# A change to a kernel

A Trainium2 kernel in raw Bass. Each change is traced through the code before it is run; then its result is given, and at the end why.

## The inputs

The reference program's inputs, by name, type and shape:

~~~text
x: float32 [32, 128, 128]
ctx_1024: float32 [32, 128, 128]
mask_Bx1xSxS2_ff0: float32 [32, 1, 128, 128]
mask_Bx1xSxS2_ik1: int32 [32, 1, 128, 128]
L0_xattn_wo_w: float32 [128, 128]
L0_xattn_wo_b: float32 [128]
L0_ffn_Wr: float32 [128, 8]
L0_ffn_br: float32 [8]
L0_ffn_W1: float32 [8, 128, 512]
L0_ffn_b1: float32 [8, 512]
L0_ffn_W2: float32 [8, 512, 128]
L0_ffn_b2: float32 [8, 128]
L1_xattn_wq: float32 [128, 128]
L1_xattn_wk: float32 [128, 128]
L1_xattn_wv: float32 [128, 128]
L1_xattn_wo: float32 [128, 128]
L1_xattn_bq: float32 [128]
L1_xattn_bk: float32 [128]
L1_xattn_bv: float32 [128]
L1_xattn_bo: float32 [128]
L1_ffn_clip_x: float32 [1]
L1_ffn_clip_down: float32 [1]
L1_ffn_w_gate: float32 [352, 128]
L1_ffn_w_up: float32 [352, 128]
L1_ffn_w_down: float32 [128, 352]
L2_xattn_Wq: float32 [128, 128]
L2_xattn_bq: float32 [128]
L2_xattn_Wk: float32 [128, 128]
L2_xattn_bk: float32 [128]
L2_xattn_Wv: float32 [128, 128]
L2_xattn_bv: float32 [128]
L2_xattn_Wo: float32 [128, 128]
L2_xattn_bo: float32 [128]
L2_ffn_slot_init: float32 [64, 128]
L2_ffn_slot_scale: float32 [64, 1]
L2_ffn_w1: float32 [64, 256]
L2_ffn_b1: float32 [64]
L2_ffn_w2: float32 [64, 64]
L2_ffn_b2: float32 [64]
L2_ffn_gru_wih: float32 [384, 128]
L2_ffn_gru_whh: float32 [384, 128]
L2_ffn_gru_bih: float32 [384]
L2_ffn_gru_bhh: float32 [384]
L2_ffn_wv: float32 [128, 128]
L2_ffn_bv: float32 [128]
L2_ffn_wo: float32 [128, 128]
L2_ffn_bo: float32 [128]
L2_ffn_tau: float32 [1]
L3_xattn_Wq: float32 [128, 1024]
L3_xattn_Wkv: float32 [128, 2048]
L3_xattn_Wout: float32 [1024, 128]
L3_xattn_bout: float32 [128]
L3_ffn_sw1: float32 [128, 256]
L3_ffn_sw2: float32 [128, 256]
L3_ffn_sw3: float32 [256, 128]
L3_ffn_ew1: float32 [8, 128, 256]
L3_ffn_ew2: float32 [8, 128, 256]
L3_ffn_ew3: float32 [8, 256, 128]
L3_ffn_rw: float32 [128, 8]
L3_ffn_rb: float32 [8]
~~~

## The kernel

This version passes the check below. Parts that the changes do not touch are left out, as marked.

~~~python
from contextlib import ExitStack
import concourse.bass as bass
import numpy as np
from concourse import mybir
F32 = mybir.dt.float32
BF16 = mybir.dt.bfloat16
F16 = mybir.dt.float16
I32 = mybir.dt.int32
ALU = mybir.AluOpType
ACT = mybir.ActivationFunctionType
AX = mybir.AxisListType.X
RMAX = bass.bass_isa.ReduceOp.max
P = 128
B, S, D = 32, 128, 128
G = 4
NG = B // G
T = G * S
H = 16
DH = D // H
DH3 = 64
IC3 = H * DH3 // P
BLK = 8
NU = G * H // BLK
# ... lines 24 to 29 left out
NC1 = len(CH1)
SLOTS, TOPS, HR = 64, 8, 64
EPS = 1e-5
MAGIC = 1.5 * 2.0 ** 23
QMAX = 127.0
NEG = -1.0e30
W_COLS = [("ident", 128), ("wo0", 128), ("wr0", E0), ("b2_0", 128),
# ... lines 37 to 41 left out
R_COLS = [("br0", E0), ("wo_b0", D), ("bv1", D), ("bo1", D), ("bv2", D), ("bo2", D), ("b2s", SLOTS),
          ("bih", 3 * D), ("bhh", 3 * D), ("bvs", D), ("bos", D), ("bout3", D), ("rb3", E3),
          ("clip_x", 1), ("clip_down", 1), ("tau", 1)]
def places(cols):
    at, out = 0, {}
    for name, n in cols:
        out[name] = (at, n)
        at += n
    return out, at
W_AT, W_N = places(W_COLS)
R_AT, R_N = places(R_COLS)
NT = 2 * T // P + E0 - 1
NQ = (NT + 3) // 4
PB = 2 * G
NP = NG // 2
NT0 = 2 * PB * S // P + E0 - 1
NQ0 = (NT0 + 3) // 4
NWS = 4
WT0 = 2 * HID0 + C0
TURN = NWS * WT0
TURN_BACK = TURN + NT0 * D
BACK = TURN_BACK + 12 * D
CONST = BACK + 2 * G * D
RANK_CONST = P + 24 + 8
GATE_T = CONST + RANK_CONST
INDEX = GATE_T + T
# ... lines 68 to 70 left out
SHARED = 4 * IC3 * D
# ... lines 72 to 77 left out
def build(nc, x_d, ctx_d, ctxT_d, mask0_d, mask1_d, w_d, r_d, rank_d, we0_d, we3_d, big3_d, wg_d, wu_d, wd_d, out_d):
    with ExitStack() as stack:
        def sb(name, shape, dt=F32):
            return stack.enter_context(nc.sbuf_tensor(name, shape, dt))
        def sem(name):
            return stack.enter_context(nc.semaphore(name))
# ... lines 84 to 96 left out
        half = sb("half", [P, G])
# ... lines 98 to 139 left out
        ps = stack.enter_context(nc.psum_tensor("ps", [P, 8, 512], F32))
        def W(name, p=P):
            a, n = W_AT[name]
            return w[0:p, a:a + n]
        def R(name):
            a, n = R_AT[name]
            return rows[:, a:a + n]
        def row_bcast(name, n):
            return R(name).unsqueeze(1).to_broadcast([P, n, R_AT[name][1]])
        def tiles(k, n=D):
            return ps[:, k, 0:G * n].rearrange("p (b n) -> p b n", b=G)
        ident = W("ident")
# ... lines 152 to 159 left out
        xs_d = [nc.dram_tensor(f"sorted_in_{g}", (NT0 * P, D), F32).ap() for g in range(NP)]
        ys_d = [nc.dram_tensor(f"sorted_out_{g}", (NT0 * P, D), F32).ap() for g in range(NP)]
        class Sorting:
            def __init__(self, const, index, batches, tiles):
                self.batches, self.tiles = batches, tiles
                self.fillable = batches * S // P
                self.tri = big[:, const:const + P]
                self.iota = big[0:1, const + P:const + P + tiles]
                self.fills = big[:, const + P + 24:const + P + 24 + self.fillable]
                self.idx = big[:, index:index + 2 * batches].bitcast(I32)
                self.gab = big[:, index + 2 * batches:index + 4 * batches]
                self.tile_e = big[0:1, index + 4 * batches:index + 4 * batches + tiles].bitcast(I32)
# ... lines 172 to 179 left out
        h_d = [nc.dram_tensor(f"hidden_{g}", (P, NC1, T), F32).ap() for g in range(NG)]
# ... lines 181 to 195 left out
        def isem(name):
            s = sem(name)
            counted.append(s)
            return s
# ... lines 200 to 239 left out
        def attention_sems(n, names):
            return {name: isem(f"{name}_{n}") for name in names}
# ... lines 242 to 256 left out
        def linker(v, semaphore):
            count = [0]
            def link(m):
                count[0] += 1
                m.then_inc(semaphore, 1)
                v.wait_ge(semaphore, count[0])
            return link
        def layernorm_stats_dve(v, f, n, x_number):
            if x_number:
                v.wait_ge(f.x_ready, x_number)
            for b in range(G):
                m = v.bn_stats(f.st[:, b, :], f.x[:, b, :])
            m.then_inc(f.ln_stats, 1)
            v.wait_ge(f.ln_stats, n)
            for b in range(G):
                m = v.bn_aggr(f.mv[:, b, :], f.st[:, b, :])
            m.then_inc(f.ln_mean, 1)
            v.wait_ge(f.ln_mean, n)
            v.tensor_scalar(f.ve[:, :], f.mv[:, :, 1], EPS, None, ALU.add).then_inc(f.ln_var, 1)
        def layernorm_pool(g, f, n):
            g.wait_ge(f.ln_var, n)
            g.tensor_tensor(f.rs[:, :], f.ve[:, :], half[:, :], ALU.pow).then_inc(f.ln_rstd, 1)
        def layernorm_apply_dve(v, f, n):
            v.wait_ge(f.ln_rstd, n)
            for b in range(G):
                m = v.tensor_scalar(f.y[:, b, :], f.x[:, b, :], f.mv[:, b, 0:1], f.rs[:, b:b + 1], ALU.subtract,
                                    ALU.mult)
            m.then_inc(f.y_ready, 1)
        def router_pe(pe, wr, bank, rows_T):
            for b in range(G):
                m = pe.matmul(ps[:, bank, b * E0:(b + 1) * E0], rows_T[:, b * S:(b + 1) * S], wr, start=True, stop=True)
            m.then_inc(moe["logits"], 1)
        def router_dve(v, link, bias, sel, bank=7, n=1):
# ... lines 290 to 307 left out
        def router_gates_dve(v, link, sel, gate, n=1):
            v.wait_ge(moe["gate_exp"], n)
            link(v.tensor_tensor(gate, gate, sel, ALU.mult))
            link(v.tensor_reduce(gs[:, G:2 * G], gate, AX, ALU.add))
            link(v.reciprocal(gs[:, 2 * G:3 * G], gs[:, G:2 * G]))
            v.tensor_tensor(gate, gate, gs[:, 2 * G:3 * G].unsqueeze(2).to_broadcast([P, G, E0]),
                            ALU.mult).then_inc(moe["gates"], 1)
            v.wait_ge(moe["gates"], n)
        def router_act(a, gate, n=1):
            a.wait_ge(moe["shifted"], n)
            a.activation(gate, lg[:, :, :], ACT.Exp).then_inc(moe["gate_exp"], 1)
        def sorted_order(tiles):
            order = []
            for t in range(tiles + 2):
                if t < tiles and t % 4 == 0:
                    order.insert(max(0, len(order) - 2), ("turn", t // 4))
                if t < tiles:
                    order.append(("hidden", t))
                if t >= 2:
                    order.append(("output", t - 2))
                    if (t - 2) % 4 == 3 or t - 2 == tiles - 1:
                        order.append(("back", (t - 2) // 4))
            return order
        def quad(q, tiles=NT):
            return 4 * q, min(4 * q + 4, tiles)
        def rank_pe(pe, sort, picked, bank, n_sel):
            n = sort.batches
            pe.wait_ge(moe["sel"], n_sel)
            pe.matmul(ps[:, bank, 0:(n + 1) * E0], sort.tri, picked.rearrange("p b e -> p (b e)"), start=True, stop=False)
            for b in range(n):
                m = pe.matmul(ps[:, bank, (b + 1) * E0:(n + 1) * E0].rearrange("p (b e) -> p b e", e=E0), ones[:, :],
                              picked[:, b:b + 1, :].to_broadcast([P, n - b, E0]), start=False, stop=(b == n - 1))
            m.then_inc(moe["rank"], 1)
# ... lines 341 to 379 left out
        with nc.Block() as block:
# ... lines 381 to 395 left out
            def _(g):
                g.memset(ones[:, :], 1.0)
                g.memset(half[:, :], -0.5)
                g.memset(hmax[:, :], 0.0)
                g.memset(va[:, :, :, :], 0.0).then_inc(setup_g, 1)
                g.wait_ge(setup_g, 1)
                g.memset(h_all[:, 13:15, :].rearrange("p a t -> p (a t)")[:, 0:G * H * (DH + 1)]
                         .rearrange("p (n d) -> p n d", d=DH + 1)[:, :, DH:DH + 1], 1.0)
                g.memset(va[:, :, :, DH:DH + 1], 1.0).then_inc(setup_g, 1)
            @block.vector
            def _(v):
# ... lines 407 to 411 left out
                v.wait_ge(small_loaded, 16 * n_small)
                v.tensor_copy(identb[:, :], ident).then_inc(w_rounded, 1)
                for t in range(7):
                    m, n = (P, FF1) if t == 6 else (CH1[t % 3][1], D)
# ... lines 416 to 430 left out
                    else:
                        for c, (at, mc) in enumerate(CH1):
                            v.tensor_copy(wdq[0:mc, c, :], pw[0:mc, c * P:(c + 1) * P])
                v.tensor_scalar(hT[:, 7, 0:P], ident, sc[:, 0:1], None, ALU.mult).then_inc(diag_ready, 1)
                v.wait_ge(scales_psum, 1)
                v.tensor_copy(dscB[:, :], ps[:, 7, 0:P])
# ... lines 437 to 473 left out
            def _(a):
                a.wait_ge(small_loaded, 16 * n_small)
                a.activation(sc[:, 6:7], R("clip_x"), ACT.Sigmoid)
                a.activation(sc[:, 7:8], R("clip_down"), ACT.Sigmoid)
        first, last = counted[0].num, counted[-1].num
        assert [s.num for s in counted] == list(range(first, last + 1))
        def next_iteration():
            nc.gpsimd.dma_reset(range(moe["scattered"].num, moe["gathered"].num + 1))
            nc.gpsimd.sem_clear(range(first, last + 1))
            nc.all_engine_barrier()
        def mask0_add(v, out, scores, mask):
            return v.tensor_tensor(out, scores, mask.unsqueeze(1).to_broadcast([P, BLK, S]), ALU.add)
        def mask1_clip(v, out, scores, mask):
            return v.scalar_tensor_tensor(out, scores, -100.0, mask.unsqueeze(1).to_broadcast([P, BLK, S]),
                                          ALU.max, ALU.min)
        ORDER = [(layer, g) for layer in range(2) for g in range(NG)]
        NST = len(ORDER)
        NUN = NST * NU
        TILES_AT = [34 + 17 * p for p in range(NP)]
        TILES_LEN = 17
        TILE_PLACES = (0, 1, 2, 2)
        def stream(j):
            return ORDER[j] if 0 <= j < NST else (None, None)
# ... lines 497 to 508 left out
        def tiles_at(place, n):
            return [tile_table[(place, n, i)] for i in range(len(TILE_PLACES)) if (place, n, i) in tile_table]
# ... lines 511 to 538 left out
        def x_group(g):
            return x_all[:, bass.ds(g * G, G), :]
        front.y, late.y, last_ln.y = front_y, y, y
        with nc.Block() as block:
# ... lines 543 to 562 left out
                def load_weights(k):
                    g, t = divmod(k, NT0)
                    if t == 0 or k < NWS:
                        sp.wait_ge(moe["tiles"], g + 1)
                    if k >= NWS:
                        sp.wait_ge(moe["expert"], k - NWS + 1)
                    e = sp.value_load(sort0[g].tile_e[:, t:t + 1], min_val=0, max_val=E0 - 1)
                    sp.dma_start(ws0[:, k % NWS, :], we0_d[bass.ds(e, 1), :, :].rearrange("e p n -> p (e n)"))\
                        .then_inc(weights_loaded[k % NWS], 16)
                def load_sorted(g):
                    sp.wait_ge(moe["scattered"], 16 * 2 * PB * (g + 1))
                    if g:
                        sp.wait_ge(moe["xT_psum"], NQ0 * g)
                    sp.dma_start(xs0[:, :, :], xs_d[g].rearrange("(t p) d -> p t d", p=P))\
                        .then_inc(moe["sorted_loaded"], 16)
# ... lines 578 to 602 left out
            def _(pe):
                aux_read = []
                def aux(reader):
                    if aux_read:
                        pe.wait_ge(*aux_read[-1])
                    aux_read.append(reader)
                def turn_y(f, n, reader):
                    pe.wait_ge(f.y_ready, n)
                    aux(reader)
                    for b in range(G):
                        m = pe.transpose(ps[:, 6, b * P:(b + 1) * P], f.y[:, b, :], ident)
                    m.then_inc(f.yT_psum, 1)
# ... lines 615 to 639 left out
                def work(place, n):
# ... lines 641 to 686 left out
                    if layer == 0 and here == (0, 4):
                        pe.wait_ge(moe["gates"], g + 1)
                        aux((moe["gateT"], g + 1))
                        for b in range(G):
                            m = pe.transpose(ps[0:E0, 6, b * S:(b + 1) * S], gates0[g % 2][:, b, :], ident)
                        m.then_inc(moe["gateT_psum"], 1)
                    layer, g = stream(j - 3)
# ... lines 694 to 713 left out
                for n in range(NUN + 2 * NU):
# ... lines 715 to 734 left out
                    if 0 <= n - 1 < NUN:
                        p = n - 1
                        for k in range(BLK):
# ... lines 738 to 741 left out
                            m = pe.transpose(ps[:, 2 + k // 4, (k % 4) * S:(k % 4 + 1) * S],
                                             pb[:, p % 2, k * S:(k + 1) * S], ident)
                            if k % 4 == 3:
                                m.then_inc(s["transposed"], 1)
# ... lines 746 to 763 left out
                    if 0 <= n - 3 < NUN:
                        pe.wait_ge(s["o_read"], n - 2)
                        for i in range(2):
                            m = pe.transpose(ps[:, 4, (2 + i) * P:(3 + i) * P], ou[:, i * S:(i + 1) * S], ident)
                        m.then_inc(s["o_turned"], 1)
                    work(2, n)
# ... lines 770 to 858 left out
                def pow_(f, n):
                    layernorm_pool(g_, f, n)
                def values(j, g):
                    g_.wait_ge(loaded[j % 2], loaded_by[j])
                    if j >= 2:
                        g_.wait_ge(s["pv"], NU * (j - 1))
                    g_.tensor_copy(vas[j % 2][:, :, :, 0:DH].rearrange("p b h d -> p (b h) d"),
                                   ctx[:, :, :].rearrange("p b (h d) -> p (b h) d", h=H)).then_inc(v_pool, 1)
# ... lines 867 to 907 left out
            def _(v):
                link = linker(v, router_steps)
                def stats(f, g, n):
                    f.x = x_group(g)
                    layernorm_stats_dve(v, f, n, 0)
                def apply(f, g, n):
                    f.x = x_group(g)
                    layernorm_apply_dve(v, f, n)
                def queries(j, there, heads_mask):
                    v.wait_ge(*there)
                    if j >= 2:
                        v.wait_ge(s["scores"], NU * (j - 1))
                    for i in range(4):
                        m = v.tensor_scalar(qms[j % 2][:, i, :], qT[:, :], heads_mask[:, i:i + 1], None, ALU.mult)
                    m.then_inc(s["q_ready"], 1)
                def tile(g, kind, t):
                    k = NT0 * g + t
                    if kind == "hidden" and k % 2:
                        v.wait_ge(moe["hid_psum"], k + 1)
                        if k >= 4:
                            v.wait_ge(moe["expert"], k - 3)
                        for c in range(C0):
                            m = v.tensor_scalar(hT[:, k % 4, c * P:(c + 1) * P], ps[:, 5, c * P:(c + 1) * P],
                                                b1_0[:, k % NWS, c:c + 1], 0.0, ALU.add, ALU.max)
                        m.then_inc(moe["hid_dve"], 1)
# ... lines 933 to 947 left out
                def work(place, n):
# ... lines 949 to 1003 left out
                    if layer == 1 and here == (3, 1):
                        v.wait_ge(last_ln.y_ready, g + 1)
                        y3 = y[:, :, :].rearrange("p b d -> p (b d)")
                        v.tensor_copy(h_all[:, g * NC1, :], y3)
                        v.tensor_reduce(ymax[:, g:g + 1], y3, AX, ALU.max, apply_absolute_value=True)
                    layer, g = stream(j - 2)
# ... lines 1010 to 1050 left out
                        layer, g = stream(j)
                        b = u // 2
                        if u == 0:
                            v.wait_ge(*((mask_ready, g + 1) if layer else (loaded[j % 2], loaded_by[j])))
                        v.wait_ge(s["scores"], n + 1)
                        if n >= 2:
                            v.wait_ge(s["transposed"], 2 * (n - 1))
                        buf = pb[:, n % 2, :].rearrange("p (j k) -> p j k", k=S)
                        (mask1_clip if layer else mask0_add)(v, buf, ps[:, 0:2, :].rearrange("p a (j k) -> p (a j) k", k=S),
                                                             masks[j % 2][:, b, :]).then_inc(s["masked"], 1)
                        v.wait_ge(s["masked"], n + 1)
                        if n >= 2:
                            v.wait_ge(s["exps"], 2 * (n - 1))
                        v.tensor_reduce(nm[:, n % 2, :], buf, AX, ALU.max, negate=True).then_inc(s["maxed"], 1)
                    work(1, n)
                    if 0 <= n - 1 < NUN:
                        p = n - 1
                        v.wait_ge(s["transposed"], 2 * p + 2)
                        if p >= 2:
                            v.wait_ge(s["pv"], p - 1)
                        v.tensor_copy(pt[:, p % 2, 4 * S:8 * S], ps[:, 3, :]).then_inc(s["p_lo"], 1)
                    work(2, n)
                    work(3, n)
        next_iteration()
        xq = [pt[:, 0, n * 256:(n + 1) * 256].bitcast(BF16) for n in range(2)]
        xqT = [pt[:, 1, n * 256:(n + 1) * 256].bitcast(BF16) for n in range(2)]
        FF_ORDER = list(range(1, NG)) + [0]
        spread = hT[:, 7, 0:P]
        with nc.Block() as block:
            @block.sync
            def _(sp):
                sp.dma_start(big[:, 0:SLOTS3], big3_d).then_inc(large_loaded, 16)
                sp.dma_start(big[:, CONST3:INDEX3], rank_d).then_inc(large_loaded, 16)
                for j, g in enumerate(FF_ORDER):
                    if g:
                        sp.wait_ge(moe["hid_dve"], (j + 1) * NC1)
                        sp.dma_start(h_d[g][:, 0:NC1 - 1, :], h_all[:, g * NC1:g * NC1 + NC1 - 1, :]).then_inc(h_stored, 16)
                        sp.dma_start(h_d[g][0:CH1[-1][1], NC1 - 1, :], h_all[0:CH1[-1][1], g * NC1 + NC1 - 1, :])\
                            .then_inc(h_stored, 16)
                sp.wait_ge(large_loaded, 16 * (n_large + 2))
                sp.wait_ge(h_stored, 32 * (NG - 1))
            @block.tensor
            def _(pe):
                t_out = ps[:, 7, 0:256].bitcast(BF16)
                def spread_max(n):
                    pe.wait_ge(max_spread, n)
                    pe.transpose(ps[:, 6, 0:P], spread, ident).then_inc(max_turned, 1)
                def turn(j):
                    pe.wait_ge(front.y_ready, j + 1)
                    if j:
                        pe.wait_ge(front.yT_ready, j)
                    for b in range(G):
                        m = pe.transpose(t_out[:, b * P:(b + 1) * P], xq[j % 2][:, b * D:(b + 1) * D], identb[:, :])
                    m.then_inc(front.yT_psum, 1)
                spread_max(1)
                turn(0)
                for j in range(NG):
                    pe.wait_ge(front.yT_ready, j + 1)
                    for c, (at, m) in enumerate(CH1):
                        if j:
                            pe.wait_ge(moe["silu"], (j - 1) * NC1 + c + 1)
                            pe.wait_ge(moe["hid_dve"], (j - 1) * NC1 + c + 1)
                        pe.matmul(ps[0:m, c, :], wgq[:, at:at + m], xqT[j % 2], start=True, stop=True)
                        pe.matmul(ps[0:m, 3 + c, :], wuq[:, at:at + m], xqT[j % 2], start=True, stop=True)\
                            .then_inc(moe["hid_psum"], 1)
                    if j + 1 < NG:
                        turn(j + 1)
                spread_max(2)
            @block.scalar
            def _(a):
                def scaled(j):
                    source = h_all[:, FF_ORDER[j] * NC1, :]
                    a.activation(source, source, ACT.Identity, scale=sc[:, 11:12], bias=sc[:, 12:13]).then_inc(x_copied, 1)
                def rounded(j):
                    a.wait_ge(quantised, j + 1)
                    if j >= 2:
                        a.wait_ge(front.yT_psum, j - 1)
                    a.activation(xq[j % 2], h_all[:, FF_ORDER[j] * NC1, :], ACT.Identity, bias=sc[:, 13:14])\
                        .then_inc(front.y_ready, 1)
                def turned(j):
                    a.wait_ge(front.yT_psum, j + 1)
                    if j >= 2:
                        a.wait_ge(moe["hid_psum"], (j - 1) * NC1)
                    a.activation(xqT[j % 2], ps[:, 7, 0:256].bitcast(BF16), ACT.Copy).then_inc(front.yT_ready, 1)
                a.wait_ge(scales, 1)
                scaled(0)
                scaled(1)
                rounded(0)
                turned(0)
                a.wait_ge(scales, 2)
                for j in range(NG):
                    if j + 2 < NG:
                        scaled(j + 2)
                    if j + 1 < NG:
                        rounded(j + 1)
                    for c, (at, m) in enumerate(CH1):
                        if c == NC1 - 1 and j + 1 < NG:
                            turned(j + 1)
                        a.wait_ge(moe["hid_psum"], j * NC1 + c + 1)
                        if j:
                            a.wait_ge(moe["hid_dve"], (j - 1) * NC1 + c + 1)
                        a.activation(hT[0:m, c, :], ps[0:m, c, :], ACT.Silu, scale=gsc[0:m, c:c + 1])\
                            .then_inc(moe["silu"], 1)
                a.activation(sc[:, 14:15], sc[:, 6:7], ACT.Exp)
            @block.vector
            def _(v):
                link = linker(v, steps)
                def spread_max(n, parts):
                    link(v.tensor_reduce(sc[:, 8:9], parts, AX, ALU.max))
                    v.tensor_scalar(spread, ones[:, :], sc[:, 8:9], None, ALU.mult).then_inc(max_spread, 1)
                    v.wait_ge(max_turned, n)
                    link(v.tensor_reduce(sc[:, 9:10], ps[:, 6, 0:P], AX, ALU.max))
                    link(v.tensor_scalar(sc[:, 10:11], sc[:, 9:10], 1.0 / QMAX, sc[:, 5 + n:6 + n], ALU.mult, ALU.mult))
                    v.reciprocal(sc[:, 11:12], sc[:, 10:11]).then_inc(scales, 1)
                def clipped(j):
                    source = h_all[:, FF_ORDER[j] * NC1, :]
                    v.wait_ge(x_copied, j + 1)
                    v.tensor_scalar(source, source, MAGIC + QMAX, MAGIC - QMAX - 1.0, ALU.min, ALU.max).then_inc(quantised, 1)
                v.memset(sc[:, 12:13], MAGIC)
                v.memset(sc[:, 13:14], -MAGIC)
                spread_max(1, ymax[:, :])
                v.tensor_scalar(gsc[:, :], gsc[:, :], sc[:, 10:11], None, ALU.mult)
                v.tensor_scalar(usc[:, :], usc[:, :], sc[:, 10:11], None, ALU.mult).then_inc(scales, 1)
                v.wait_ge(scales, 2)
                clipped(0)
                for j, g in enumerate(FF_ORDER):
                    if j + 1 < NG:
                        clipped(j + 1)
                    for c, (at, m) in enumerate(CH1):
                        v.wait_ge(moe["silu"], j * NC1 + c + 1)
                        v.scalar_tensor_tensor(h_all[0:m, g * NC1 + c, :], ps[0:m, 3 + c, :], usc[0:m, c:c + 1],
                                               hT[0:m, c, :], ALU.mult, ALU.mult).then_inc(moe["hid_dve"], 1)
                    for c, (at, m) in enumerate(CH1):
                        v.wait_ge(moe["hid_dve"], j * NC1 + c + 1)
                        i = v.tensor_reduce(hmax[0:m, g * NC1 + c:g * NC1 + c + 1], h_all[0:m, g * NC1 + c, :], AX, ALU.max,
                                            apply_absolute_value=True)
                link(i)
                spread_max(2, hmax[:, :])
                link(v.tensor_scalar(dscB[:, :], dscB[:, :], sc[:, 10:11], None, ALU.mult))
        next_iteration()
        FILL = 3
        L2_AT = [[NU * g + u if g < FILL else NU * FILL + 2 * NU * (g - FILL) + 2 * u for u in range(NU)] for g in range(NG)]
        L3_AT = [[L2_AT[FILL][0] + 1 + 2 * IC3 * g + 2 * c for c in range(IC3)] for g in range(NG)]
        ROW_AT = [[at[2 * b + 1] + (4 if g == FILL - 1 else 3) for b in range(G)] for g, at in enumerate(L2_AT)]
        SLOT_AT = [10, 22, 41, 57, 73, 89, 105, 121]
        MOE_AT = [at[IC3 - 1] + 4 for at in L3_AT]
        FIRST = -16
        units = sorted([(L2_AT[g][u], 2, g, u) for g in range(NG) for u in range(NU)] +
                       [(L3_AT[g][c], 3, g, c) for g in range(NG) for c in range(IC3)])
        unit_at = {hs: n for n, (hs, _, _, _) in enumerate(units)}
        number = {unit[1:]: n for n, unit in enumerate(units)}
        TAIL = units[-1][0] + 5
        QK_AT, V_AT, OUT_AT = {}, {}, {}
        for g in range(NG):
            for c, at in enumerate(L3_AT[g]):
                QK_AT[at - 3] = (g, c)
                V_AT[at - 2] = (g, c)
                if c % 2:
                    OUT_AT[at + (4 if (g, c) != (NG - 1, IC3 - 1) else 3)] = (g, c)
        def find(times, hs):
            for g, at in enumerate(times):
                if at == hs:
                    return g
            return None
        def pro_at(hs, offset):
            return find([at[0] + offset for at in L2_AT], hs)
        def slot_at(hs, offset):
            return find([at + offset for at in SLOT_AT], hs)
        def moe_at(hs, offset):
            return find([at + offset for at in MOE_AT], hs)
        BANK_T, BANK_PV, BANK_A, BANK_B, BANK_X, BANK_Z = range(2, 8)
        NSH = G
        NTILE = NSH + NT
        WINDOW = 16
        TABLE = [(0, 0, "hidden", 0), (0, 2, "hidden", 1), (1, 1, "hidden", 2), (2, 0, "hidden", 3), (2, 2, "turn", 0),
# ... lines 1226 to 1229 left out
        TAIL_TABLE = [(i // 2, 2 * (i % 2), "hidden", i) for i in range(NTILE)]
        TAIL_TABLE += [((NSH + 4 * q) // 2 - 1, 2, "turn", q) for q in range(NQ)]
        TAIL_WINDOW = 10
# ... lines 1233 to 1238 left out
        GATHER_AT = [start + len(window[g]) + 2 for g, start in enumerate(tiles_from)]
        LAST = GATHER_AT[-1] + 6
        def ends_quad(i):
            return i in (NSH - 1, NTILE - 1) or (i >= NSH and (i - NSH) % 4 == 3)
        def quad_of(i):
            return 0 if i < NSH else 1 + (i - NSH) // 4
# ... lines 1245 to 1263 left out
        TAIL_BANKS = [BANK_X, 0, 1, BANK_T]
        x_bank, x_before, z_bank, z_before = {}, {}, {}, {}
        MOE_FROM = tiles_from[0]
        alternating = [n for n, unit in enumerate(units) if unit[0] < MOE_FROM]
        def score_bank(n):
            return BANK_X if n in alternating and n % 2 else 0
        def score_bank_free(n):
            before = [k for k in range(n) if score_bank(k) == score_bank(n)]
            return before[-1] + 1 if before else 0
        x_before_moe = [n for n in alternating if n % 2][-1] + 1
        x_last = {BANK_X: (att_b["exps"], 2 * x_before_moe), 0: (att_b["exps"], 2 * len(units)), 1: (att_b["exps"], 2 * len(units)), BANK_T: (att_b["p_lo"], len(units))}
        z_last = {BANK_Z: (att_b["exps"], 2 * x_before_moe), BANK_A: (att_b["k3_col"], NG * IC3)}
        uses = 0
        for hs, place, item in order:
# ... lines 1278 to 1288 left out
        def tile_items(place, hs):
            return pe_items.get((hs, place), ())
        def evacuations(place, hs):
            return act_items.get((hs, place), ())
        def hidden_rows(place, hs):
            return dve_items.get((hs, place), ())
        def slot512(n, count=1):
            return h_all[:, n:n + count, :].rearrange("p a t -> p (a t)")
        def by_batch(buf):
            return buf.rearrange("p (b d) -> p b d", b=G)
# ... lines 1299 to 1304 left out
        hbuf = h_all[:, 2:5, :]
        hq = spare[:, :, :].rearrange("p a t -> p (a t)").bitcast(BF16)[:, 0:NC1 * T]\
            .rearrange("p (c t) -> p c t", c=NC1)
        y_s = by_batch(slot512(5))
        yT_s = slot512(6)
# ... lines 1310 to 1339 left out
        n2 = dict(att_b)
        with nc.Block() as block:
            @block.sync
            def _(sp):
                def load_weights(k):
                    g, t = divmod(k, NT)
                    if t == 0 or k < NW3:
                        sp.wait_ge(moe["tiles"], g + 1)
                    if k >= NW3:
                        gb, tb = divmod(k - NW3, NT)
                        sp.wait_ge(moe["expert"], NTILE * gb + NSH + tb + 1)
                    e = sp.value_load(sort3[g].tile_e[:, t:t + 1], min_val=0, max_val=E0 - 1)
                    sp.dma_start(ws3[:, k % NW3, :], we3_d[bass.ds(e, 1), :, :].rearrange("e p n -> p (e n)"))\
                        .then_inc(weights_loaded[k % NW3], 16)
                for hs in range(FIRST, LAST + 1):
                    g = pro_at(hs, -12)
                    if g:
                        sp.wait_ge(quantised, 6 * g)
                        sp.dma_start(hbuf[:, 0:NC1 - 1, :], h_d[g][:, 0:NC1 - 1, :]).then_inc(h_loaded, 16)
                        sp.dma_start(hbuf[0:CH1[-1][1], NC1 - 1, :], h_d[g][0:CH1[-1][1], NC1 - 1, :]).then_inc(h_loaded, 16)
                    g = pro_at(hs, -8)
                    if g:
# ... lines 1362 to 1400 left out
            def _(pe):
                read_a, read_b = [], []
                def bank_a(reader):
                    if read_a:
                        pe.wait_ge(*read_a[-1])
                    read_a.append(reader)
                def bank_b(reader):
                    if read_b:
                        pe.wait_ge(*read_b[-1])
                    read_b.append(reader)
                def turn_y(f, n):
                    pe.wait_ge(f.y_ready, n)
                    bank_b((f.yT_ready, n))
                    for b in range(G):
                        m = pe.transpose(ps[:, BANK_B, b * P:(b + 1) * P], f.y[:, b, :], ident)
                    m.then_inc(f.yT_psum, 1)
                def tile(g, kind, i):
# ... lines 1418 to 1423 left out
                    if kind == "turn":
                        first, end = quad(i)
                        pe.wait_ge(moe["sorted_loaded"], 16 * (g + 1))
                        for j in range(first, end):
                            m = pe.transpose(ps[:, bank, (j - first) * P:(j - first + 1) * P], xs3[:, j, :], ident)
                        m.then_inc(moe["xT_psum"], 1)
                    if kind == "hidden":
# ... lines 1431 to 1433 left out
                        else:
                            pe.wait_ge(moe["xT"], NQ * g + t // 4 + 1)
                            pe.wait_ge(weights_loaded[sw % NW3], 16 * (sw // NW3 + 1))
                            weights, rows_T = w3[:, sw % NW3], xsT3[t // 4 % 3][:, (t % 4) * P:(t % 4 + 1) * P]
                        for half in range(2):
                            for c in range(C3):
                                m = pe.matmul(ps[:, bank, (2 * half + c) * P:(2 * half + c + 1) * P],
                                              weights[:, half, c, :], rows_T, start=True, stop=True)
                        m.then_inc(moe["hid_psum"], 1)
                    if kind == "output":
# ... lines 1444 to 1453 left out
                def work(place, hs):
# ... lines 1455 to 1498 left out
                    if g is not None and place == 0:
                        pe.wait_ge(quantised, 6 * (g + 1))
                        bank_b((n2["down_read"], g + 1))
                        for b in range(G):
                            for c, (at, m) in enumerate(CH1):
                                j = pe.matmul(ps[:, BANK_B, b * D:(b + 1) * D], hq[0:m, c, b * S:(b + 1) * S],
                                              wdq[0:m, c, :], start=(c == 0), stop=(c == NC1 - 1))
                        j.then_inc(down_psum, 1)
                    g = pro_at(hs, -3)
# ... lines 1508 to 1538 left out
                    if g is not None and place == 2:
# ... lines 1540 to 1544 left out
                        for q in range(2):
                            m = pe.transpose(ps[:, BANK_B, 256 + q * P:256 + (q + 1) * P],
                                             alpha[:, 2 * q:2 * q + 2, :].rearrange("p b s -> p (b s)"), ident)
                        m.then_inc(slot["in_psum"], 1)
                    g = slot_at(hs, 5)
# ... lines 1550 to 1567 left out
                    if g is not None and place == 0:
                        pe.wait_ge(slot["new"], g + 1)
                        bank_b((slot["newT"], g + 1))
                        for q in range(2):
                            m = pe.transpose(ps[:, BANK_B, q * P:(q + 1) * P], hnew[:, q, :], ident)
                        m.then_inc(slot["newT_psum"], 1)
                    if g is not None and place == 2:
# ... lines 1575 to 1619 left out
                def values(hs):
                    p = unit_at.get(hs - 2)
                    if p is not None:
# ... lines 1623 to 1627 left out
                        if layer == 2:
# ... lines 1629 to 1631 left out
                            for k in range(BLK):
                                i, a = divmod(k, 4)
                                m = pe.matmul(ps[32 * a:32 * a + DH, BANK_PV, i * S:(i + 1) * S],
                                              vas[g % 2][:, b, BLK * c + k, 0:DH], pt[:, p % 2, k * S:(k + 1) * S],
                                              start=True, stop=True)
                        else:
                            pe.wait_ge(n2["v_row"], IC3 * g + t + 1)
                            for b in range(G):
                                for a in range(2):
                                    k = G * a + b
                                    m = pe.matmul(ps[64 * a:64 * a + 64, BANK_PV, b * S:(b + 1) * S],
                                                  v3[t % 2][:, b * D + a * DH3:b * D + (a + 1) * DH3],
                                                  pt[:, p % 2, k * S:(k + 1) * S], start=True, stop=True)
                        m.then_inc(n2["pv"], 1)
                for hs in range(FIRST, LAST + 1):
# ... lines 1647 to 1649 left out
                        bank = score_bank(n)
                        if score_bank_free(n):
                            pe.wait_ge(n2["exps"], 2 * score_bank_free(n))
                        if layer == 2:
                            b, c = divmod(t, 2)
                            if c == 0:
                                pe.wait_ge(n2["q_ready"], G * g + b + 1)
                                if g:
                                    pe.wait_ge(n2["k_col"], g)
                            for k in range(BLK):
                                i, a = divmod(k, 2)
                                at = 32 * (2 * c + a)
                                m = pe.matmul(ps[:, bank + a, i * S:(i + 1) * S], qm[at:at + 32, i, b * S:(b + 1) * S],
                                              keys[g % 2][at:at + 32, b * S:(b + 1) * S], start=True, stop=True)
                        else:
                            pe.wait_ge(n2["q_col"], IC3 * g + t + 1)
                            pe.wait_ge(n2["k3_col"], IC3 * g + t + 1)
                            for b in range(G):
                                for a in range(2):
                                    m = pe.matmul(ps[:, bank + a, b * S:(b + 1) * S],
                                                  q3[t % 2][64 * a:64 * a + 64, b * S:(b + 1) * S],
                                                  k3[t % 2][64 * a:64 * a + 64, b * S:(b + 1) * S], start=True, stop=True)
                        m.then_inc(n2["scores"], 1)
                    work(0, hs)
                    p = unit_at.get(hs - 1)
                    for half in range(2):
                        if p is not None:
                            pe.wait_ge(n2["p_normed"], 2 * p + 1 + half)
                            if half:
                                pe.wait_ge(n2["p_hi"], p + 1)
                            elif p:
                                pe.wait_ge(n2["p_lo"], p)
                            for k in range(4):
                                m = pe.transpose(ps[:, BANK_T, k * S:(k + 1) * S],
                                                 pb[:, p % 2, (4 * half + k) * S:(4 * half + k + 1) * S], ident)
                            m.then_inc(n2["transposed"], 1)
                        if half == 0:
                            values(hs)
                            work(1, hs)
                    work(2, hs)
            @block.scalar
            def _(a):
                def tile(g, kind, i):
                    bank = x_bank.get((g, kind, i))
                    if kind == "turn":
                        first, end = quad(i)
                        a.wait_ge(moe["xT_psum"], NQ * g + i + 1)
                        if NQ * g + i >= 3:
                            last = min(NT, 4 * (i - 3) + 4) if i >= 3 else None
                            a.wait_ge(moe["hid_psum"], NTILE * g + NSH + last if last is not None
                                      else NTILE * (g - 1) + NSH + min(NT, 4 * (i - 3 + NQ) + 4))
                        a.activation(xsT3[i % 3][:, 0:(end - first) * P], ps[:, bank, 0:(end - first) * P], ACT.Copy)\
                            .then_inc(moe["xT"], 1)
                    if kind == "hidden":
                        k = NTILE * g + i
                        a.wait_ge(moe["hid_psum"], k + 1)
                        if k >= 2:
                            a.wait_ge(moe["hid_dve"], k - 1)
                        a.activation(u3[k % 2], ps[:, bank, 0:2 * P], ACT.Tanh, scale=0.5).then_inc(moe["silu"], 1)
                    if kind == "back":
# ... lines 1710 to 1716 left out
                def copy_yT(f, n, out):
                    a.wait_ge(f.yT_psum, n)
                    a.activation(out, ps[:, BANK_B, :], ACT.Copy).then_inc(f.yT_ready, 1)
                def work(place, hs):
# ... lines 1721 to 1784 left out
                    if g is not None and place in (1, 2):
                        half = place - 1
                        a.wait_ge(slot["oT_psum"], 2 * g + half + 1)
                        a.activation(outT.rearrange("p (q a t) -> p a q t", q=2, a=2)[:, half],
                                     ps[:, BANK_B, 0:2 * S].rearrange("p (q t) -> p q t", q=2), ACT.Copy)\
                            .then_inc(slot["oT"], 1)
# ... lines 1791 to 1805 left out
                for hs in range(FIRST, LAST + 1):
                    n, p = unit_at.get(hs), unit_at.get(hs - 1)
                    for half in range(2):
                        if n is not None:
                            if half == 0:
                                a.wait_ge(n2["maxed"], n + 1)
                                if n >= 2:
                                    a.wait_ge(n2["transposed"], 2 * (n - 1))
                            for k in range(4):
                                e = 4 * half + k
                                m = a.activation(pb[:, n % 2, e * S:(e + 1) * S], ps[:, score_bank(n) + half, k * S:(k + 1) * S], ACT.Exp,
                                                 bias=nm[:, n % 2, e:e + 1], accum_out=sums[:, 8 * (n % 2) + e:8 * (n % 2) + e + 1])
                            m.then_inc(n2["exps"], 1)
                        if half == 0:
                            if p is not None:
                                a.wait_ge(n2["transposed"], 2 * p + 1)
                                if p >= 2:
                                    a.wait_ge(n2["pv"], p - 1)
                                a.activation(pt[:, p % 2, 0:4 * S], ps[:, BANK_T, :], ACT.Copy).then_inc(n2["p_hi"], 1)
                            work(1, hs)
                    p = unit_at.get(hs - 2)
                    if p is not None:
                        _, layer, g, t = units[p]
                        a.wait_ge(n2["pv"], p + 1)
                        if layer == 2:
                            k = NU * g + t
                            if k >= 4:
                                a.wait_ge(n2["row_psum"], (k - 4) // 2 + 1)
                            a.activation(ous[t % 4], ps[:, BANK_PV, 0:2 * S], ACT.Copy).then_inc(n2["o_read"], 1)
                        else:
                            k = IC3 * g + t
                            if g and t < 3:
                                a.wait_ge(n2["out_psum"], IC3 // 2 * g)
                            elif t >= 3:
                                a.wait_ge(n2["out_psum"], IC3 // 2 * g + (t - 3) // 2 + 1)
                            a.activation(oT3[t % 3], ps[:, BANK_PV, :], ACT.Copy).then_inc(n2["o_read"], 1)
                    work(2, hs)
            @block.gpsimd
            def _(g_):
                def pow_(f, n):
                    layernorm_pool(g_, f, n)
                def add_bias(f, g, bias):
                    g_.wait_ge(f.y_ready, g + 1)
                    g_.tensor_tensor(x_group(g), x_group(g), row_bcast(bias, G), ALU.add).then_inc(n2["bias_" + bias], 1)
                def norm(n, half):
                    g_.wait_ge(n2["sums_turned"], 2 * n + half + 1)
                    p4 = pb[:, n % 2, 4 * half * S:4 * (half + 1) * S].rearrange("p (k s) -> p k s", k=4)
                    r4 = rcs[:, 8 * (n % 2) + 4 * half:8 * (n % 2) + 4 * half + 4]
                    g_.tensor_tensor(p4, p4, r4.unsqueeze(2).to_broadcast([P, 4, S]), ALU.mult).then_inc(n2["p_normed"], 1)
                for hs in range(FIRST, LAST + 1):
                    n, p = unit_at.get(hs), unit_at.get(hs - 1)
# ... lines 1857 to 1908 left out
            def _(v):
# ... lines 1910 to 1912 left out
                def stats(f, g):
                    f.x = x_group(g)
                    layernorm_stats_dve(v, f, g + 1, 0)
                def apply(f, g):
                    f.x = x_group(g)
                    layernorm_apply_dve(v, f, g + 1)
                def quantise(g, n):
                    block, kind = divmod(n, 3)
                    m, c0, c1_ = ((P, 0, NC1 - 1), (CH1[-1][1], NC1 - 1, NC1))[block]
                    h = (hbuf if g else h_all)[0:m, c0:c1_, :]
                    if n == 0:
# ... lines 1924 to 2133 left out
                def hs_rows():
                    return hs_c[:, :].unsqueeze(1).to_broadcast(both)
                def sums_inv(n, half):
                    at = 8 * (n % 2) + 4 * half
                    v.wait_ge(n2["exps"], 2 * n + half + 1)
                    if n >= 2:
                        v.wait_ge(n2["p_normed"], 2 * (n - 2) + half + 1)
                    v.reciprocal(rcs[:, at:at + 4], sums[:, at:at + 4]).then_inc(n2["sums_turned"], 1)
                for hs in range(FIRST, LAST + 1):
# ... lines 2143 to 2155 left out
                    if p is not None:
                        v.wait_ge(n2["transposed"], 2 * p + 2)
                        if p >= 2:
                            v.wait_ge(n2["pv"], p - 1)
                        v.tensor_copy(pt[:, p % 2, 4 * S:8 * S], ps[:, BANK_T, :]).then_inc(n2["p_lo"], 1)
                    work(2, hs)
        next_iteration()
        with nc.Block() as block:
            @block.sync
            def _(sp):
                sp.wait_ge(out_stored, 16 * NG)
def pack(parts, names, height):
    return np.concatenate([np.asarray(parts[name], np.float32).reshape(height, -1) for name, _ in names], axis=1)
def kernel(**inputs):
# ... lines 2170 to 2172 left out
    def col(v):
        return v.reshape(-1, 1)
    def pad(v):
        return np.concatenate([v, np.zeros((P - v.shape[0], v.shape[1]), v.dtype)], axis=0)
    def head_rows(v):
        out = np.zeros((P, 4, D), np.float32)
        for block in range(4):
            for k in range(4):
                at = (4 * block + k) * DH
                out[32 * k:32 * k + DH, block, :] = v[at:at + DH, :]
        return out.reshape(P, 4 * D)
    h_of = np.arange(P) // DH % 4
    head = (h_of[:, None] == np.arange(4)[None, :]).astype(np.float32)
    below = np.tile((np.arange(E0)[None, :] < np.arange(E0)[:, None]).astype(np.float32).reshape(1, -1), (P, 1))
    parts = {
# ... lines 2188 to 2196 left out
        "slot": np.tile(a["L2_ffn_slot_init"], (2, 1)), "slot_scale": np.tile(a["L2_ffn_slot_scale"], (2, 1)),
# ... lines 2198 to 2207 left out
    def down(v, chunks):
        return v.reshape(v.shape[0], chunks, P, v.shape[2]).transpose(2, 0, 1, 3).reshape(P, -1)
    inner = IC3 * P
    steps = np.concatenate([np.arange(24), P * np.arange(8)]).astype(np.float32)
    arrays = {
# ... lines 2213 to 2215 left out
        "rank": np.concatenate([np.triu(np.ones((P, P), np.float32), 1), np.tile(steps, (P, 1))], axis=1),
# ... lines 2217 to 2227 left out
    args = [nc.dram_tensor(f"in_{k}", v.shape, mybir.dt.from_np(v.dtype), kind="ExternalInput").ap()
            for k, v in arrays.items()]
    out = nc.dram_tensor("out", (B, S, D), F32, kind="ExternalOutput").ap()
# ... lines 2231 to 2234 left out
~~~

## The check

Each version is built for the chip and then run in the instruction-level simulator with its race detector on. The run must end, and the outputs must be finite and agree with the reference within bounds. A version can fail by a data race, a semaphore race, a deadlock, NaN or inf, wrong values, a read of memory that it has not written, or a refusal by the build. The simulator fills memory that was never written with NaN and refuses most reads of bytes that still belong to an earlier tile. The race detector takes semaphore waits and drains, with what follows from them, as order. Queue order serves between TensorE's matmuls and transposes, except in the row-tile case below; on another engine it does not order a compute instruction's write after an earlier compute instruction's read, whatever the distance. It also counts as data races, when nothing orders them, two engines on one PSUM bank and 32-partition quadrant, reads included; two matmuls from different row tiles of one tiling mode into one bank and quadrant; and two Pool instructions in which different Q7 cores both read or both write the same 16 partitions, the cores being counted from each operand's start partition. A wait on an engine's compute instruction covers its earlier compute instructions. Most reads of SBUF or PSUM bytes last written under another tensor's name are refused, padding included.

## Change 1, to the kernel above

~~~diff
--- before.py
+++ after.py
@@ -1075,6 +1075,7 @@
         xq = [pt[:, 0, n * 256:(n + 1) * 256].bitcast(BF16) for n in range(2)]
         xqT = [pt[:, 1, n * 256:(n + 1) * 256].bitcast(BF16) for n in range(2)]
         FF_ORDER = list(range(1, NG)) + [0]
+        IDLE_B = 3
         spread = hT[:, 7, 0:P]
         with nc.Block() as block:
             @block.sync
@@ -1102,7 +1103,11 @@
                     for b in range(G):
                         m = pe.transpose(t_out[:, b * P:(b + 1) * P], xq[j % 2][:, b * D:(b + 1) * D], identb[:, :])
                     m.then_inc(front.yT_psum, 1)
+                def idle_work(count):
+                    for k in range(count):
+                        pe.matmul(ps[:, 7, 256 + k % 2 * P:256 + (k % 2 + 1) * P], ident, ident, start=True, stop=True)
                 spread_max(1)
+                idle_work(IDLE_B * NC1)
                 turn(0)
                 for j in range(NG):
                     pe.wait_ge(front.yT_ready, j + 1)
@@ -1113,6 +1118,7 @@
                         pe.matmul(ps[0:m, c, :], wgq[:, at:at + m], xqT[j % 2], start=True, stop=True)
                         pe.matmul(ps[0:m, 3 + c, :], wuq[:, at:at + m], xqT[j % 2], start=True, stop=True)\
                             .then_inc(moe["hid_psum"], 1)
+                        idle_work(IDLE_B)
                     if j + 1 < NG:
                         turn(j + 1)
                 spread_max(2)
@@ -1189,6 +1195,7 @@
                 link(v.tensor_scalar(dscB[:, :], dscB[:, :], sc[:, 10:11], None, ALU.mult))
         next_iteration()
         FILL = 3
+        IDLE_C = 3
         L2_AT = [[NU * g + u if g < FILL else NU * FILL + 2 * NU * (g - FILL) + 2 * u for u in range(NU)] for g in range(NG)]
         L3_AT = [[L2_AT[FILL][0] + 1 + 2 * IC3 * g + 2 * c for c in range(IC3)] for g in range(NG)]
         ROW_AT = [[at[2 * b + 1] + (4 if g == FILL - 1 else 3) for b in range(G)] for g, at in enumerate(L2_AT)]
@@ -1674,11 +1681,15 @@
                     p = unit_at.get(hs - 1)
                     for half in range(2):
                         if p is not None:
-                            pe.wait_ge(n2["p_normed"], 2 * p + 1 + half)
                             if half:
                                 pe.wait_ge(n2["p_hi"], p + 1)
                             elif p:
                                 pe.wait_ge(n2["p_lo"], p)
+                            if half == 0 and hs < L3_AT[0][0]:
+                                for k in range(IDLE_C):
+                                    pe.matmul(ps[:, BANK_T, k % 4 * P:(k % 4 + 1) * P], ident, ident,
+                                              start=True, stop=True)
+                            pe.wait_ge(n2["p_normed"], 2 * p + 1 + half)
                             for k in range(4):
                                 m = pe.transpose(ps[:, BANK_T, k * S:(k + 1) * S],
                                                  pb[:, p % 2, (4 * half + k) * S:(4 * half + k + 1) * S], ident)
~~~

### Trace

1. The hunks in order.
 - Hunk 1 adds `IDLE_B = 3`, a Python constant.
 - Hunk 2 adds `idle_work`, which writes PSUM bank 7, columns 256:384 and 384:512, from `ident`. It is called with 9 after `spread_max(1)`.
 - Hunk 3 calls `idle_work(3)` after each `c` pair of the gate/up matmuls.
 - Hunk 4 adds `IDLE_C = 3`.
 - Hunk 5 moves the `p_normed` wait behind the `p_hi`/`p_lo` wait. It also puts three matmuls into `BANK_T` before the half-0 transposes while `hs < L3_AT[0][0]`.

2. Shapes and legality. `256 + k % 2 * P` gives 256 for k = 0 and 384 for k = 1; the ends are 384 and 512. Both fit the 512 fp32 columns of bank 7. `k % 4 * P` with k = 0, 1, 2 gives 0, 128, 256, ending at 384 in bank 2. Operands are `ident`, fp32 [128,128] in SBUF, on all rows and columns, with fp32 output in PSUM. `spread_max` already reads `ident` in this block after the barrier, so those bytes are loaded. The products are identity matrices, hence finite.

3. Bytes in bank 7. `t_out = ps[:, 7, 0:256].bitcast(BF16)` is 512 bf16 columns, bytes 0:1024. The idle output covers bytes 1024:2048. The bytes are disjoint, but the bank is shared, and the Trainium skill's PSUM page makes any two engines on one bank and quadrant a collision even at disjoint columns. So the question is whether ACT can read bank 7 in `turned` while an idle matmul runs.

4. First trip in the middle block. PE does `spread_max(1)` (bank 6), nine idle matmuls, then `turn(0)`, which increments `yT_psum` to 1. ACT reads bank 7 only after `a.wait_ge(front.yT_psum, 1)`. The last transpose of `turn(0)` carries that increment, and matmuls complete in program order, so all nine are finished. PE then stops at `pe.wait_ge(front.yT_ready, 1)`, incremented by the ACT read itself. The idle matmuls after c = 0, 1 and 2 follow that wait.

5. Middle and last trips. After c = 2 of j = 0, `turn(1)` runs and `yT_psum` becomes 2. The next PE instruction is the wait `yT_ready >= 2`, with no idle matmul between. For j = 1, ACT calls `turned(2)` before its c = 2 `Silu`, but it waits for `yT_psum` 3, which comes from `turn(2)` after all nine idle matmuls of j = 1. With NG = 8, j = 7 waits for `yT_ready` 8; no further `turned` exists. Its idle matmuls precede `spread_max(2)`, whose `max_turned` increment DVE waits for. Each window therefore alternates strictly.

6. Other users of bank 7 there. DVE reads bank 6 and banks 3 to 5; ACT `Silu` reads banks 0 to 2. Uses in earlier blocks lie before `next_iteration()`, which ends in `nc.all_engine_barrier()`. Accumulation: every gate/up matmul is `start=True, stop=True` in banks 0 to 5, so no open group in bank 7 loses its bits.

7. Progress of the middle block. The idle matmuls wait for nothing, and `hid_psum` still increments once per `c`, so no count shifts. Can they delay something in a circle? No; they only take time.

8. Range of hunk 5. NU = 4*16/8 = 8, so `L2_AT[3][0]` = 24 and `L3_AT[0][0]` = 25. Idle matmuls run for hs = 1 to 24, with p the unit of hs-1, p = 0 to 23.

9. Is bank 2 free at those matmuls? Middle trip p = 5: PE waits `p_lo >= 5`, which DVE's copy of unit 4 from `ps[:, BANK_T, :]` increments. ACT's read of unit 4's first half was passed by `p_hi >= 5` before unit 4's second half. Both readers are done. ACT next reads after `transposed >= 11`, from unit 5's half-0 transposes, after the idle matmuls. Half 1 gets none. p = 23 is alike with `p_lo >= 23`.

10. The first unit, p = 0, has no `p_lo` wait, and now no `p_normed` wait before the idle writes. Is there an earlier reader of bank 2 in this block? The printed banks for the prologue are `BANK_B` (y turns, down); `BANK_T` as a tile bank is in `TAIL_BANKS` with `x_last` at `p_lo` of all units, a late use. Parts of `work` and `tile` are left out, so this cannot be closed fully; no printed line reads bank 2 earlier.

11. Contents after the idle writes. Four transposes rewrite columns 0:512 entirely, so idle values never reach `pt`. All accesses to bank 2 here use 128 rows, so no two different row tiles meet.

12. Moved wait. Does `p_lo` before `p_normed` close a cycle? `p_lo >= p` needs `transposed >= 2p`, issued a unit earlier, and `pv >= p-2`. `p_hi >= p+1` needs `transposed >= 2p+1`, issued in half 0 just before. Neither needs the later wait. The pb read still follows `pe.wait_ge(n2["p_normed"], 2 * p + 1 + half)`. The same waits precede the transposes.

13. Weighing. No fault appears. The riskiest new access is the bank 7 writing beside ACT's `turned` read, closed by `pe.wait_ge(front.yT_ready, j + 1)`; the p = 0 writing to bank 2 is the remaining small doubt. The forecast is that the version passes.

Verdict before the run: it passes the check (chance of passing: 94 in 100).

### Result

The version passed the check. It also gave the right result on a Trainium2 chip.

## Why change 1 passed

A near version failed with a data race:

~~~text
PsumBankConflict: PSUM bank conflict (core 0): PE WRITE(ps) and the earlier Activation READ(ps) both use PSUM bank 3, partitions 0-31, and nothing orders them: the earlier instruction is Activation instruction #1657 and engine PE is only synchronized with Activation instructions through #1652.
Prior Instruction I-25143 : ACT Activation wait:S[pv_a]>=1 out=[dt.float32@o_set:[[512, 128], [1, 256]]] in=[dt.float32@ps_set+1536:[[4096, 128], [1, 256]], 0, 1, 0] func=ActivationFunctionType.Copy  update:S[o_read_a]++1
[cut]
~~~

From that version to this one:

~~~diff
--- before.py
+++ after.py
@@ -1688,5 +1688,5 @@
                             if half == 0 and hs < L3_AT[0][0]:
                                 for k in range(IDLE_C):
-                                    pe.matmul(ps[:, BANK_PV, 256 + k % 2 * P:256 + (k % 2 + 1) * P], ident, ident,
+                                    pe.matmul(ps[:, BANK_T, k % 4 * P:(k % 4 + 1) * P], ident, ident,
                                               start=True, stop=True)
                             pe.wait_ge(n2["p_normed"], 2 * p + 1 + half)
~~~

Both idle groups write PSUM banks that other engines read, and the PSUM skill page counts any two engines on one bank and quadrant as a collision, even at disjoint columns. The place easiest to break is the group before the half-0 transposes.

The near version wrote `BANK_PV`, bank 3 (offset 1536 = 3 × 512). The earlier access in its message is ACT's 256-column copy after `pv` >= 1, so unit 0's `a.activation(ous[t % 4], ps[:, BANK_PV, 0:2 * S], ACT.Copy)`. ACT issues that copy at hs = 2, after its `p_hi` copy of unit 1. PE's waits on `p_hi` and `p_lo` therefore do not reach it. The write at hs = 3 (p = 2) is the likely other party, since the printed part of the message names no PE instruction.

With `BANK_T` the existing waits cover exactly the readers. `pe.wait_ge(n2["p_lo"], p)` follows DVE's copy of the previous unit. That unit's `pe.wait_ge(n2["p_hi"], p + 1)` followed ACT's copy. The next reader waits for `transposed`, raised only after the idle writes, and the four transposes overwrite all 512 columns.

In bank 7, ACT reads only between `yT_psum` and `yT_ready`. PE waits for `yT_ready` before the next idle matmul.

The trace in hindsight. The forecast was right. Step 9 decided the `BANK_T` writes with p = 5 (`p_lo` >= 5, `p_hi` >= 5, next reader at `transposed` >= 11), and steps 4 and 5 decided bank 7. The recount agrees on L2_AT[3][0] = 24, L3_AT[0][0] = 25, p = 0 to 23, and nine idle matmuls per j. Step 10 rested on left-out lines of `work` and `tile` for the unguarded p = 0 write. The pass settles for the checker that no unordered reader of bank 2 stands before it. The correct result on a chip agrees but does not by itself prove the order.

To carry over. When filler matmuls are added to a PSUM bank in use, list every other-engine access, read or write, to that bank in the same 32-partition quadrants, not just to the columns, and find what orders each one, a wait or an all-engine barrier: before the filler for an earlier access, and behind the filler for the next one, such as a wait on a later PE matmul or transpose. A wait on an earlier instruction of the same engine does not cover a later read.
